# Hand-synchronised five-engine kernel for a long-convolution attention layer fused with a quantised gated FFN, software-pipelined over blocks of four heads

A Trainium2 kernel in raw Bass, reviewed for correctness before it was run.

## The reference

~~~python
import numpy as np
import jax
import jax.numpy as jnp
def _softmax(x, axis=-1):
    return jax.nn.softmax(x, axis=axis)
def _gelu(x):
    return jax.nn.gelu(x, approximate=True)
def _silu(x):
    return jax.nn.silu(x)
def _sigmoid(x):
    return jax.nn.sigmoid(x)
def _layernorm(x, axis=-1, eps=1e-05):
    m = jnp.mean(x, axis=axis, keepdims=True)
    v = jnp.var(x, axis=axis, keepdims=True)
    return (x - m) / jnp.sqrt(v + eps)
def _scatter_add(tgt, idx, src, axis=0):
    return tgt.at[idx].add(src)
def _segment_sum(src, seg, n):
    return jax.ops.segment_sum(src, seg, n)
kernel_name = 'mk_xattn_ffn_d1_seqx_r8_dadb35'
def setup_inputs(seed: int=0):
    np.random.seed(seed)
    _w = jnp.asarray
    def _rec_inputs():
        import jax
        import jax.numpy as jnp
        _rk = jax.random.key(seed)
        x = 0.0003765 + 1 * jax.random.normal(jax.random.fold_in(_rk, 1), (8, 128, 256), jnp.float32)
        _lenS = 128 - jax.random.randint(jax.random.fold_in(_rk, 7), (8,), 0, max(1, 128 // 4) + 1, jnp.int32)
        _lenS2 = 128 - jax.random.randint(jax.random.fold_in(_rk, 8), (8,), 0, max(1, 128 // 4) + 1, jnp.int32)
        _ctx_2048P = jax.random.normal(jax.random.fold_in(_rk, 11), (8, 16, 256), jnp.float32)
        _ctx_2048c = jax.random.dirichlet(jax.random.fold_in(_rk, 511), 0.3 * jnp.ones((16,), jnp.float32), (8, 128))
        _ctx_2048t = jnp.einsum('bsk,bkd->bsd', _ctx_2048c, _ctx_2048P)
        _ctx_2048t = _ctx_2048t * jax.lax.rsqrt(jnp.mean(jnp.square(_ctx_2048t)) + 1e-12) * 0.953939
        ctx_2048 = -0.000292821 + 1.00034 * (_ctx_2048t + 0.3 * jax.random.normal(jax.random.fold_in(_rk, 611), (8, 128, 256), jnp.float32))
        return (x, ctx_2048)
    x, ctx_2048 = _rec_inputs()
    def _L0_xattn_setup():
        import jax, jax.numpy as jnp
        import numpy as np
        key = jax.random.key(seed)
        k1, k2, k3, k4, k5 = jax.random.split(key, 5)
        B, D_MODEL, L = (2, 128, 256)
        HEAD_DIM = 8
        H = D_MODEL // HEAD_DIM
        return {'k': jax.random.normal(k1, (B, D_MODEL, L), dtype=jnp.float32), 'v': jax.random.normal(k2, (B, D_MODEL, L), dtype=jnp.float32), 'q': jax.random.normal(k3, (B, D_MODEL, L), dtype=jnp.float32), 'ssm_kernel': jax.random.normal(k4, (H, L), dtype=jnp.float32), 'D': jax.random.normal(k5, (H,), dtype=jnp.float32), 'head_dim': HEAD_DIM}
    _L0_xattn_all = _L0_xattn_setup()
    _L0_xattn_in = {k: v for k, v in _L0_xattn_all.items() if k in ('ssm_kernel', 'D')}
    del _L0_xattn_all
    def _L0_ffn_setup():
        import jax, jax.numpy as jnp
        import numpy as np
        DIM = 256
        HID = 704
        ZERO_POINT = 128.0
        def _qlinear(x, wq, scale):
            W = (wq.astype(jnp.float32) - ZERO_POINT) * scale[:, None]
            return jnp.einsum('bsd,hd->bsh', x, W)
        key = jax.random.key(seed)
        ks = jax.random.split(key, 7)
        B, S = (4, 256)
        sg = jax.random.uniform(ks[1], (HID,)) * (0.02 / np.sqrt(DIM)) + 0.0001
        su = jax.random.uniform(ks[3], (HID,)) * (0.02 / np.sqrt(DIM)) + 0.0001
        sd = jax.random.uniform(ks[5], (DIM,)) * (0.02 / np.sqrt(HID)) + 0.0001
        return {'x': jax.random.normal(ks[0], (B, S, DIM), dtype=jnp.float32), 'wq_gate': jax.random.randint(ks[2], (HID, DIM), 0, 32, dtype=jnp.int32), 's_gate': sg, 'wq_up': jax.random.randint(ks[4], (HID, DIM), 0, 32, dtype=jnp.int32), 's_up': su, 'wq_down': jax.random.randint(ks[6], (DIM, HID), 0, 32, dtype=jnp.int32), 's_down': sd}
    _L0_ffn_all = _L0_ffn_setup()
    _L0_ffn_in = {k: v for k, v in _L0_ffn_all.items() if k in ('wq_gate', 's_gate', 'wq_up', 's_up', 'wq_down', 's_down')}
    del _L0_ffn_all
    return {'x': x, 'ctx_2048': ctx_2048, 'L0_xattn_ssm_kernel': _L0_xattn_in['ssm_kernel'], 'L0_xattn_D': _L0_xattn_in['D'], 'L0_ffn_wq_gate': _L0_ffn_in['wq_gate'], 'L0_ffn_s_gate': _L0_ffn_in['s_gate'], 'L0_ffn_wq_up': _L0_ffn_in['wq_up'], 'L0_ffn_s_up': _L0_ffn_in['s_up'], 'L0_ffn_wq_down': _L0_ffn_in['wq_down'], 'L0_ffn_s_down': _L0_ffn_in['s_down']}
def reference(x, ctx_2048, L0_xattn_ssm_kernel, L0_xattn_D, L0_ffn_wq_gate, L0_ffn_s_gate, L0_ffn_wq_up, L0_ffn_s_up, L0_ffn_wq_down, L0_ffn_s_down):
    import jax
    import jax.numpy as jnp
    def _L0_xattn_ref(k, v, q, ssm_kernel, D, head_dim):
        import jax, jax.numpy as jnp
        import numpy as np
        B, HD, L = k.shape
        H = HD // head_dim
        fft_size = 2 * L
        k_ = k.reshape(B, H, head_dim, L)
        v_ = v.reshape(B, H, head_dim, L)
        q_ = q.reshape(B, H, head_dim, L)
        kv = jnp.einsum('bhil,bhjl->bijhl', k_, v_)
        kv_f = jnp.fft.rfft(kv, n=fft_size)
        kernel_f = jnp.fft.rfft(ssm_kernel, n=fft_size)
        y = jnp.fft.irfft(kv_f * kernel_f, n=fft_size)[..., :L]
        out = y + kv * D[None, None, None, :, None]
        out = jnp.einsum('bijhl,bhil->bjhl', out, q_)
        out = jnp.transpose(out, (0, 2, 1, 3)).reshape(B, H * head_dim, L)
        return out.astype(k.dtype)
    def _L0_ffn_ref(x, wq_gate, s_gate, wq_up, s_up, wq_down, s_down):
        import jax, jax.numpy as jnp
        import numpy as np
        DIM = 256
        HID = 704
        ZERO_POINT = 128.0
        def _qlinear(x, wq, scale):
            W = (wq.astype(jnp.float32) - ZERO_POINT) * scale[:, None]
            return jnp.einsum('bsd,hd->bsh', x, W)
        gate = _qlinear(x, wq_gate, s_gate)
        gate = jax.nn.silu(gate)
        up = _qlinear(x, wq_up, s_up)
        return _qlinear(gate * up, wq_down, s_down)
    x = x + _L0_xattn_ref(ctx_2048, ctx_2048, _layernorm(x, axis=-1), L0_xattn_ssm_kernel, L0_xattn_D, 8)
    x = x + _L0_ffn_ref(_layernorm(x, axis=-1), L0_ffn_wq_gate, L0_ffn_s_gate, L0_ffn_wq_up, L0_ffn_s_up, L0_ffn_wq_down, L0_ffn_s_down)
    return x
_drawn_inputs = setup_inputs
def setup_inputs(seed=0):
    import zlib
    import numpy as np
    out = dict(_drawn_inputs(seed))
    spreads = {}
    factors = {'L0_ffn_s_gate': 8.0, 'L0_ffn_s_up': 8.0, 'L0_ffn_s_down': 8.0}
    for name, (base, spread) in spreads.items():
        noise = np.random.default_rng([zlib.crc32(name.encode()), seed]).standard_normal(out[name].shape)
        drawn = base * np.exp(spread * noise) if base else spread * noise
        out[name] = jnp.asarray(drawn.astype(out[name].dtype))
    for name, factor in factors.items():
        out[name] = (out[name] * factor).astype(out[name].dtype)
    return out
~~~

## The kernel

A first version; none has passed the check yet.

The kernel runs the whole layer in one raw program of four blocks. GpSimd forms the 36 symmetric k·k channel pairs per head, TensorE convolves them with a Toeplitz matrix built from zero-padded taps (skip weight folded into tap 0), VectorE multiplies by the transposed normalised q, and accumulating transposes sum eight slots back into row layout. The FFN of block i-1 is interleaved with the attention of block i. It uses fp16 high/low splits for gate and up, float32r high/low splits for down, and integer weights kept exact. Counting semaphores indexed by block order every buffer, and the eight PSUM banks are split as four for the convolution, one for transposes and sums, two for gate/up and one for down.

~~~python
from contextlib import ExitStack
import concourse.bass as bass
from concourse import mybir
F32 = mybir.dt.float32
F32R = mybir.dt.float32r
F16 = mybir.dt.float16
I32 = mybir.dt.int32
ALU = mybir.AluOpType
ACT = mybir.ActivationFunctionType
P = 128
B, H, C, L = 8, 16, 8, 256
HID = 704
ZERO_POINT = 128.0
EPS = 1e-5
HALVES = L // P
EXT = C + C // 2
PAIRS = C * (C // 2) + C // 2
COLS = B * PAIRS
TILE_HEADS = P // (B * C)
BLOCK_HEADS = 2 * TILE_HEADS
TILES = H // TILE_HEADS
BLOCKS = H // BLOCK_HEADS
ROWS = 2 * P
CHUNKS = -(-HID // P)
CHANNEL = B * TILE_HEADS
SPARE = 3 * CHANNEL
BACK = 4 * P + SPARE
CROSS = BACK + 3 * (P + SPARE)
TERMS = CROSS + P
SLOT_AT = [0, P, 2 * P, 3 * P, BACK, BACK + P + SPARE, BACK + 2 * (P + SPARE), CROSS]
def view(ap, offset, dims):
    return bass.AP(ap.tensor, ap.offset + offset, [list(ap.ap[0])] + [list(d) for d in dims])
def chunk_size(t):
    return min(P, HID - t * P)
def build(nc, x, ctx_ext, taps, skip, wg_t, s_gate, wu_t, s_up, wd_t, s_down, taps_pad, out):
    with ExitStack() as ctx:
        def sb(name, shape, dt=F32):
            return ctx.enter_context(nc.sbuf_tensor(name, shape, dt))
        def sem(name):
            return ctx.enter_context(nc.semaphore(name))
        x_sb = sb("x_sb", [P, TILES, L])
        k_ext = sb("k_ext", [P, H, HALVES, EXT * B])
        products = sb("products", [P, H, HALVES * COLS])
        toeplitz = sb("toeplitz", [P, BLOCK_HEADS, L])
        taps_sb = sb("taps_sb", [H, P + L])
        skip_sb = sb("skip_sb", [H, 1])
        ident = sb("ident", [P, P])
        q_rows = sb("q_rows", [P, 2, L])
        q_ext = sb("q_ext", [P, 2, TILE_HEADS * HALVES * EXT * B])
        terms = sb("terms", [P, 2, HALVES * TERMS])
        f_rows = sb("f_rows", [P, 2, L])
        f_hi = sb("f_hi", [P, HALVES, ROWS], F16)
        f_lo = sb("f_lo", [P, HALVES, ROWS], F16)
        stats_q = sb("stats_q", [P, TILES, 6])
        moments_q = sb("moments_q", [P, TILES, 2])
        variance_q = sb("variance_q", [P, TILES])
        rstd_q = sb("rstd_q", [P, TILES])
        stats_f = sb("stats_f", [P, 2, 6])
        moments_f = sb("moments_f", [P, 2, 2])
        variance_f = sb("variance_f", [P, 2])
        rstd_f = sb("rstd_f", [P, 2])
        minus_half = sb("minus_half", [P, TILES])
        wg_int = sb("wg_int", [P, HALVES, HID], I32)
        wu_int = sb("wu_int", [P, HALVES, HID], I32)
        wd_int = sb("wd_int", [P, CHUNKS, L], I32)
        wg = sb("wg", [P, HALVES, HID], F16)
        wu = sb("wu", [P, HALVES, HID], F16)
        wd = sb("wd", [P, CHUNKS, L], F32R)
        sg_sb = sb("sg_sb", [P, CHUNKS])
        su_sb = sb("su_sb", [P, CHUNKS])
        sd_sb = sb("sd_sb", [P, L])
        gate_act = sb("gate_act", [P, 2, ROWS])
        hidden = sb("hidden", [P, 2, ROWS])
        h_hi = sb("h_hi", [P, 3, ROWS], F32R)
        h_lo = sb("h_lo", [P, 3, ROWS], F32R)
        ffn_out = sb("ffn_out", [P, 2, L])
        BANK = 512
        conv = [ctx.enter_context(nc.psum_tensor(f"conv{n}", [P, 2 * BANK], F32)) for n in range(2)]
        HALF0 = BANK - COLS
        turn = ctx.enter_context(nc.psum_tensor("turn", [P, 2, L], F32))
        gate_up = [ctx.enter_context(nc.psum_tensor(f"gate_up{n}", [P, 2, ROWS], F32)) for n in range(2)]
        down = ctx.enter_context(nc.psum_tensor("down", [P, 2, L], F32))
        taps_loaded = sem("taps_loaded")
        taps_zeroed = sem("taps_zeroed")
        taps_ready = sem("taps_ready")
        taps_stored = sem("taps_stored")
        toeplitz_loaded = [sem(f"toeplitz_loaded{s}") for s in range(BLOCK_HEADS)]
        x0_loaded, x_loaded = sem("x0_loaded"), sem("x_loaded")
        k0_loaded, k_loaded = sem("k0_loaded"), sem("k_loaded")
        w_loaded = sem("w_loaded")
        w_ready = sem("w_ready")
        ident_zeroed, ident_ready = sem("ident_zeroed"), sem("ident_ready")
        products_ready = sem("products_ready")
        conv_done = sem("conv_done")
        half_ready = sem("half_ready")
        q_stats = sem("q_stats")
        q_moments = sem("q_moments")
        q_variance = sem("q_variance")
        q_rstd = sem("q_rstd")
        q_normed = sem("q_normed")
        q_turned = sem("q_turned")
        q_ready = sem("q_ready")
        terms_ready = sem("terms_ready")
        summed = sem("summed")
        x1_steps = sem("x1_steps")
        f_rstd = sem("f_rstd")
        f_normed = sem("f_normed")
        f_turned = sem("f_turned")
        f_hi_ready = sem("f_hi_ready")
        f_lo_ready = sem("f_lo_ready")
        gate_up_done = sem("gate_up_done")
        gate_act_ready = sem("gate_act_ready")
        hidden_ready = sem("hidden_ready")
        h_hi_ready = sem("h_hi_ready")
        h_lo_ready = sem("h_lo_ready")
        chunk_down = sem("chunk_down")
        out_scaled = sem("out_scaled")
        out_ready = sem("out_ready")
        out_stored = sem("out_stored")
        def wait(eng, semaphore, per_block, block, offset):
            if isinstance(block, int):
                if per_block * block + offset > 0:
                    eng.wait_ge(semaphore, per_block * block + offset)
            else:
                assert per_block + offset >= 0
                eng.wait_ge(semaphore, block * per_block + offset)
        block = ctx.enter_context(nc.Block())
        @block.sync
        def _(sp):
            def load_toeplitz(i, s):
                src = bass.AP(taps_pad.tensor, (i * BLOCK_HEADS + s) * (P + L) + 1, [[1, P], [1, L]])
                sp.dma_start(toeplitz[:, s, :], src).then_inc(toeplitz_loaded[s], 16)
            def store(i, r):
                wait(sp, out_ready, 2, i, r + 1)
                sp.dma_start(out_at(i, r), x_at(i, r)).then_inc(out_stored, 16)
            def out_at(i, r):
                return out[bass.ds((i * 2 + r) * P, P), :]
            def x_at(i, r):
                return x_sb[:, bass.ds(i * 2 + r, 1), :]
            sp.dma_start(taps_sb[:, P:], taps).then_inc(taps_loaded, 16)
            sp.dma_start(skip_sb[:, :], skip).then_inc(taps_loaded, 16)
            sp.dma_start(k_ext[:, 0:BLOCK_HEADS], ctx_ext[:, 0:BLOCK_HEADS]).then_inc(k0_loaded, 16)
            sp.dma_start(x_sb[:, 0:2, :], x[0:ROWS, :].rearrange("(t p) l -> p t l", p=P)).then_inc(x0_loaded, 16)
            sp.wait_ge(taps_ready, 1)
            sp.dma_start(taps_pad, taps_sb[:, :]).then_inc(taps_stored, 16)
            sp.wait_ge(taps_stored, 16)
            for s in range(BLOCK_HEADS):
                load_toeplitz(0, s)
            sp.dma_start(k_ext[:, BLOCK_HEADS:], ctx_ext[:, BLOCK_HEADS:]).then_inc(k_loaded, 16)
            sp.dma_start(wg_int[:, :, :], wg_t.rearrange("(c p) n -> p c n", p=P)).then_inc(w_loaded, 16)
            sp.dma_start(wu_int[:, :, :], wu_t.rearrange("(c p) n -> p c n", p=P)).then_inc(w_loaded, 16)
            full = (CHUNKS - 1) * P
            sp.dma_start(wd_int[:, 0:CHUNKS - 1, :], wd_t[0:full, :].rearrange("(t p) n -> p t n", p=P)).then_inc(w_loaded, 16)
            sp.dma_start(wd_int[0:HID - full, CHUNKS - 1, :], wd_t[full:HID, :]).then_inc(w_loaded, 16)
            sp.dma_start(sg_sb[:, :], s_gate).then_inc(w_loaded, 16)
            sp.dma_start(su_sb[:, :], s_up).then_inc(w_loaded, 16)
            sp.dma_start(sd_sb[:, :], s_down.partition_broadcast(P)).then_inc(w_loaded, 16)
            sp.dma_start(x_sb[:, 2:TILES, :], x[ROWS:, :].rearrange("(t p) l -> p t l", p=P)).then_inc(x_loaded, 16)
            def reload(i):
                for s in range(BLOCK_HEADS):
                    wait(sp, conv_done, BLOCK_HEADS, i, s + 1)
                    load_toeplitz(i + 1, s)
            reload(0)
            with sp.Fori(1, BLOCKS - 1) as i:
                reload(i)
                store(i - 1, 0)
                store(i - 1, 1)
            for i in range(BLOCKS - 2, BLOCKS):
                store(i, 0)
                store(i, 1)
            sp.wait_ge(out_stored, 16 * TILES)
        @block.gpsimd
        def _(pool):
            nc.gpsimd.memset(minus_half[:, :], -0.5).then_inc(half_ready, 1)
            nc.gpsimd.memset(ident[:, :], 0.0).then_inc(ident_zeroed, 1)
            pool.wait_ge(half_ready, 1)
            pool.wait_ge(ident_zeroed, 1)
            nc.gpsimd.affine_select(out=ident[:, :], in_=ident[:, :], compare_op=ALU.not_equal, fill=1.0,
                                    base=0, pattern=[[-1, P]], channel_multiplier=1).then_inc(ident_ready, 1)
            def multiply_pairs(n):
                k = k_ext[:, bass.ds(n, 1)]
                o = products[:, bass.ds(n, 1)]
                nc.gpsimd.tensor_tensor(
                    view(o, 0, [[COLS, HALVES], [C * B, 4], [1, C * B]]),
                    view(k, 0, [[EXT * B, HALVES], [0, 4], [1, C * B]]),
                    view(k, 0, [[EXT * B, HALVES], [B, 4], [1, C * B]]), ALU.mult)
                nc.gpsimd.tensor_tensor(
                    view(o, 4 * C * B, [[COLS, HALVES], [1, 4 * B]]),
                    view(k, 0, [[EXT * B, HALVES], [1, 4 * B]]),
                    view(k, 4 * B, [[EXT * B, HALVES], [1, 4 * B]]), ALU.mult).then_inc(products_ready, 1)
            def root(base, power, result, done):
                nc.gpsimd.tensor_tensor(result, base, power, ALU.pow).then_inc(done, 1)
            def root_q(tiles, count):
                pool.wait_ge(q_variance, count)
                root(variance_q[:, tiles], minus_half[:, tiles], rstd_q[:, tiles], q_rstd)
            def root_f(i, r):
                wait(pool, x1_steps, 8, i, 4 * r + 4)
                wait(pool, f_normed, 2, i, r - 1)
                root(variance_f[:, r:r + 1], minus_half[:, 0:1], rstd_f[:, r:r + 1], f_rstd)
            def low_hidden(i, t):
                m = chunk_size(t)
                wait(pool, h_hi_ready, CHUNKS, i, t + 1)
                wait(pool, chunk_down, CHUNKS, i, t - 2)
                nc.gpsimd.tensor_tensor(h_lo[0:m, t % 3, :], hidden[0:m, t % 2, :], h_hi[0:m, t % 3, :],
                                        ALU.subtract).then_inc(h_lo_ready, 1)
            def add_ffn(i, r):
                x1 = x_sb[:, bass.ds(i * 2 + r, 1), :]
                wait(pool, out_scaled, 2, i, r + 1)
                nc.gpsimd.tensor_tensor(x1, x1, ffn_out[:, r:r + 1, :], ALU.add).then_inc(out_ready, 1)
            def step(i, attention, ffn, more):
                following = 4 * i + 4
                if ffn:
                    root_f(i - 1, 1)
                if more:
                    multiply_pairs(following)
                if ffn:
                    low_hidden(i - 1, 0)
                    low_hidden(i - 1, 1)
                if attention:
                    root_f(i, 0)
                if more:
                    multiply_pairs(following + 1)
                if ffn:
                    low_hidden(i - 1, 2)
                    low_hidden(i - 1, 3)
                if more:
                    multiply_pairs(following + 2)
                if ffn:
                    low_hidden(i - 1, 4)
                    low_hidden(i - 1, 5)
                if more:
                    multiply_pairs(following + 3)
                if ffn:
                    add_ffn(i - 1, 0)
                    add_ffn(i - 1, 1)
            pool.wait_ge(k0_loaded, 16)
            multiply_pairs(0)
            multiply_pairs(1)
            root_q(slice(0, 2), 1)
            multiply_pairs(2)
            multiply_pairs(3)
            root_q(slice(2, TILES), 2)
            pool.wait_ge(k_loaded, 16)
            step(0, True, False, True)
            with pool.Fori(1, BLOCKS - 1) as i:
                step(i, True, True, True)
            step(BLOCKS - 1, True, True, False)
            step(BLOCKS, False, True, False)
        @block.scalar
        def _(act):
            def evict_q(i):
                for r in range(2):
                    wait(act, q_turned, 2, i, r + 1)
                    wait(act, terms_ready, BLOCK_HEADS, i, 2 * r + 2 - BLOCK_HEADS)
                    o, src = q_ext[:, r, :], turn[:, 1, :]
                    half, head = EXT * B, HALVES * EXT * B
                    nc.scalar.activation(
                        view(o, 0, [[head, TILE_HEADS], [half, HALVES], [1, C * B]]),
                        view(src, 0, [[1, TILE_HEADS], [P, HALVES], [TILE_HEADS, C * B]]), ACT.Copy)
                    last = nc.scalar.activation(
                        view(o, C * B, [[head, TILE_HEADS], [half, HALVES], [1, 4 * B]]),
                        view(src, 0, [[1, TILE_HEADS], [P, HALVES], [TILE_HEADS, 4 * B]]), ACT.Copy)
                    last.then_inc(q_ready, 1)
            def evict_f(r, i):
                wait(act, f_turned, 2, i, r + 1)
                nc.scalar.activation(f_hi[:, :, r * P:(r + 1) * P],
                                     turn[:, 1, :].rearrange("p (c n) -> p c n", c=HALVES),
                                     ACT.Copy).then_inc(f_hi_ready, 1)
            def gate(i, t):
                m = chunk_size(t)
                wait(act, gate_up_done, CHUNKS, i, t + 1)
                wait(act, hidden_ready, CHUNKS, i, t - 1)
                nc.scalar.activation(gate_act[0:m, t % 2, :], gate_up[t % 2][0:m, 0, :], ACT.Silu,
                                     scale=sg_sb[0:m, t:t + 1]).then_inc(gate_act_ready, 1)
            def hidden_high(i, t):
                m = chunk_size(t)
                wait(act, hidden_ready, CHUNKS, i, t + 1)
                wait(act, chunk_down, CHUNKS, i, t - 2)
                nc.scalar.activation(h_hi[0:m, t % 3, :], hidden[0:m, t % 2, :], ACT.Copy).then_inc(h_hi_ready, 1)
            def convert_weights():
                act.wait_ge(w_loaded, 7 * 16)
                nc.scalar.activation(wg[:, :, :], wg_int[:, :, :], ACT.Copy, bias=-ZERO_POINT)
                nc.scalar.activation(wu[:, :, :], wu_int[:, :, :], ACT.Copy, bias=-ZERO_POINT)
                nc.scalar.activation(wd[:, 0:CHUNKS - 1, :], wd_int[:, 0:CHUNKS - 1, :], ACT.Copy, bias=-ZERO_POINT)
                m = chunk_size(CHUNKS - 1)
                nc.scalar.activation(wd[0:m, CHUNKS - 1, :], wd_int[0:m, CHUNKS - 1, :], ACT.Copy,
                                     bias=-ZERO_POINT).then_inc(w_ready, 1)
            def step(i, attention, ffn):
                if attention:
                    evict_q(i)
                if ffn:
                    evict_f(0, i - 1)
                    evict_f(1, i - 1)
                    for t in range(CHUNKS):
                        gate(i - 1, t)
                        if t >= 1:
                            hidden_high(i - 1, t - 1)
                    hidden_high(i - 1, CHUNKS - 1)
            step(0, True, False)
            convert_weights()
            with act.Fori(1, BLOCKS) as i:
                step(i, True, True)
            step(BLOCKS, False, True)
        @block.vector
        def _(dve):
            dve.memset(taps_sb[:, 0:P], 0.0).then_inc(taps_zeroed, 1)
            dve.wait_ge(taps_loaded, 32)
            dve.wait_ge(taps_zeroed, 1)
            dve.tensor_tensor(taps_sb[:, P:P + 1], taps_sb[:, P:P + 1], skip_sb[:, :], ALU.add).then_inc(taps_ready, 1)
            def tile_of(i, r):
                return x_sb[:, bass.ds(i * 2 + r, 1), :].rearrange("p t l -> p (t l)")
            def variances_q(tiles, count):
                for t in tiles:
                    last = dve.bn_stats(stats_q[:, t, :], x_sb[:, t, :])
                last.then_inc(q_stats, 1)
                dve.wait_ge(q_stats, count)
                for t in tiles:
                    last = dve.bn_aggr(moments_q[:, t, :], stats_q[:, t, :])
                last.then_inc(q_moments, 1)
                dve.wait_ge(q_moments, count)
                dve.tensor_scalar(variance_q[:, tiles[0]:tiles[-1] + 1],
                                  view(moments_q[:, tiles[0], :], 1, [[2, len(tiles)]]), EPS, None,
                                  ALU.add).then_inc(q_variance, 1)
            def norm_q(i):
                for r in range(2):
                    tile = bass.ds(i * 2 + r, 1)
                    wait(dve, q_turned, 2, i, r - 1)
                    dve.tensor_scalar(q_rows[:, r, :], tile_of(i, r),
                                      moments_q[:, tile, 0:1].rearrange("p t c -> p (t c)"), rstd_q[:, tile],
                                      ALU.subtract, ALU.mult).then_inc(q_normed, 1)
            def add_attention(i, r):
                x1 = tile_of(i, r)
                wait(dve, summed, 2, i, r + 1)
                dve.tensor_tensor(x1, x1, turn[:, 0, :], ALU.add).then_inc(x1_steps, 1)
                wait(dve, x1_steps, 8, i, 4 * r + 1)
                dve.bn_stats(stats_f[:, r, :], x1).then_inc(x1_steps, 1)
                wait(dve, x1_steps, 8, i, 4 * r + 2)
                dve.bn_aggr(moments_f[:, r, :], stats_f[:, r, :]).then_inc(x1_steps, 1)
                wait(dve, x1_steps, 8, i, 4 * r + 3)
                dve.tensor_scalar(variance_f[:, r:r + 1], moments_f[:, r, 1:2], EPS, None,
                                  ALU.add).then_inc(x1_steps, 1)
            def norm_f(i, r):
                wait(dve, f_rstd, 2, i, r + 1)
                wait(dve, f_turned, 2, i, r - 1)
                dve.tensor_scalar(f_rows[:, r, :], tile_of(i, r), moments_f[:, r, 0:1], rstd_f[:, r:r + 1],
                                  ALU.subtract, ALU.mult).then_inc(f_normed, 1)
            def multiply_terms(i, s):
                r, h = s // TILE_HEADS, s % TILE_HEADS
                wait(dve, conv_done, BLOCK_HEADS, i, s + 1)
                if h == 0:
                    wait(dve, q_ready, 2, i, r + 1)
                    wait(dve, summed, 2, i, r - 1)
                y = conv[s % 2][:, :]
                q = q_ext[:, r, :]
                z = terms[:, r, :]
                half = EXT * B
                q0 = h * HALVES * half
                to = TILE_HEADS
                dve.tensor_tensor(view(z, h, [[TERMS, HALVES], [P, 4], [to, C * B]]),
                                  view(y, HALF0, [[COLS, HALVES], [C * B, 4], [1, C * B]]),
                                  view(q, q0, [[half, HALVES], [B, 4], [1, C * B]]), ALU.mult)
                dve.tensor_tensor(view(z, h + BACK + CHANNEL,
                                       [[TERMS, HALVES], [P + SPARE + CHANNEL, 3], [to, C * B]]),
                                  view(y, HALF0 + C * B, [[COLS, HALVES], [C * B, 3], [1, C * B]]),
                                  view(q, q0, [[half, HALVES], [0, 3], [1, C * B]]), ALU.mult)
                dve.tensor_tensor(view(z, h + BACK - 2 * CHANNEL,
                                       [[TERMS, HALVES], [P + SPARE + CHANNEL, 3], [to, 3 * B]]),
                                  view(y, HALF0 + (C + 5) * B, [[COLS, HALVES], [C * B, 3], [1, 3 * B]]),
                                  view(q, q0 + 5 * B, [[half, HALVES], [0, 3], [1, 3 * B]]), ALU.mult)
                dve.tensor_tensor(view(z, h + CROSS, [[TERMS, HALVES], [4 * CHANNEL, 2], [to, 4 * B]]),
                                  view(y, HALF0 + 4 * C * B, [[COLS, HALVES], [0, 2], [1, 4 * B]]),
                                  view(q, q0 + 4 * B, [[half, HALVES], [4 * B, 2], [1, 4 * B]]),
                                  ALU.mult).then_inc(terms_ready, 1)
            def low_f(i, r):
                wait(dve, f_hi_ready, 2, i, r + 1)
                dve.tensor_tensor(f_lo[:, :, r * P:(r + 1) * P],
                                  turn[:, 1, :].rearrange("p (c n) -> p c n", c=HALVES),
                                  f_hi[:, :, r * P:(r + 1) * P], ALU.subtract).then_inc(f_lo_ready, 1)
            def hidden_units(i, t):
                m = chunk_size(t)
                wait(dve, gate_act_ready, CHUNKS, i, t + 1)
                wait(dve, h_lo_ready, CHUNKS, i, t - 1)
                dve.scalar_tensor_tensor(out=hidden[0:m, t % 2, :], in0=gate_up[t % 2][0:m, 1, :],
                                         scalar=su_sb[0:m, t:t + 1], in1=gate_act[0:m, t % 2, :],
                                         op0=ALU.mult, op1=ALU.mult).then_inc(hidden_ready, 1)
            def scale_out(i):
                wait(dve, chunk_down, CHUNKS, i, CHUNKS)
                for r in range(2):
                    wait(dve, out_ready, 2, i, r - 1)
                    dve.tensor_tensor(ffn_out[:, r, :], down[:, r, :], sd_sb[:, :],
                                      ALU.mult).then_inc(out_scaled, 1)
            def step(i, attention, ffn):
                if attention:
                    norm_q(i)
                if ffn:
                    add_attention(i - 1, 1)
                    low_f(i - 1, 0)
                    norm_f(i - 1, 1)
                if attention:
                    multiply_terms(i, 0)
                if ffn:
                    low_f(i - 1, 1)
                if attention:
                    multiply_terms(i, 1)
                if ffn:
                    hidden_units(i - 1, 0)
                    hidden_units(i - 1, 1)
                if attention:
                    multiply_terms(i, 2)
                    add_attention(i, 0)
                if ffn:
                    hidden_units(i - 1, 2)
                    hidden_units(i - 1, 3)
                if attention:
                    norm_f(i, 0)
                    multiply_terms(i, 3)
                if ffn:
                    hidden_units(i - 1, 4)
                    hidden_units(i - 1, 5)
                    scale_out(i - 1)
            dve.wait_ge(x0_loaded, 16)
            variances_q(range(0, 2), 1)
            dve.wait_ge(x_loaded, 16)
            variances_q(range(2, TILES), 2)
            dve.wait_ge(q_rstd, 1)
            step(0, True, False)
            dve.wait_ge(q_rstd, 2)
            with dve.Fori(1, BLOCKS) as i:
                step(i, True, True)
            step(BLOCKS, False, True)
        @block.tensor
        def _(pe):
            def turn_q(i, r):
                wait(pe, q_normed, 2, i, r + 1)
                if r == 0:
                    wait(pe, f_lo_ready, 2, i, -2)
                    wait(pe, q_ready, 2, i, 0)
                else:
                    wait(pe, q_ready, 2, i, r)
                for c in range(HALVES):
                    last = nc.tensor.transpose(turn[:, 1, c * P:(c + 1) * P],
                                               q_rows[:, r, c * P:(c + 1) * P], ident[:, :])
                last.then_inc(q_turned, 1)
            def turn_f(i, r, q_blocks):
                wait(pe, f_normed, 2, i, r + 1)
                if r == 0:
                    wait(pe, q_ready, 2, q_blocks, 0)
                else:
                    wait(pe, f_lo_ready, 2, i, r)
                for c in range(HALVES):
                    last = nc.tensor.transpose(turn[:, 1, c * P:(c + 1) * P],
                                               f_rows[:, r, c * P:(c + 1) * P], ident[:, :])
                last.then_inc(f_turned, 1)
            def convolve(i, s):
                wait(pe, products_ready, BLOCK_HEADS, i, s + 1)
                wait(pe, toeplitz_loaded[s], 16, i, 16)
                wait(pe, terms_ready, BLOCK_HEADS, i, s - 1)
                y = conv[s % 2]
                halves = [products[:, bass.ds(i * BLOCK_HEADS + s, 1), c * COLS:(c + 1) * COLS]
                          .rearrange("p h n -> p (h n)") for c in range(HALVES)]
                within, across = toeplitz[:, s, 0:P], toeplitz[:, s, P:L]
                nc.tensor.matmul(y[:, HALF0:BANK], within, halves[0], start=True, stop=True)
                nc.tensor.matmul(y[:, BANK:BANK + COLS], within, halves[1], start=True, stop=False)
                nc.tensor.matmul(y[:, BANK:BANK + COLS], across, halves[0], start=False,
                                 stop=True).then_inc(conv_done, 1)
            def sum_terms(i, r):
                wait(pe, terms_ready, BLOCK_HEADS, i, 2 * r + 2)
                wait(pe, x1_steps, 8, i, 4 * r - 3)
                z = terms[:, r, :]
                for c in range(HALVES):
                    for slot in range(C):
                        cols = view(z, c * TERMS + SLOT_AT[slot], [[1, P]])
                        last = nc.tensor.matmul(turn[:, 0, c * P:(c + 1) * P], cols, ident[:, :],
                                                is_transpose=True, start=(slot == 0), stop=(slot == C - 1))
                last.then_inc(summed, 1)
            def gates(i, t):
                m = chunk_size(t)
                if t == 0:
                    wait(pe, f_lo_ready, 2, i, 2)
                wait(pe, hidden_ready, CHUNKS, i, t - 1)
                for n, w in enumerate((wg, wu)):
                    for c in range(HALVES):
                        for part in (f_hi, f_lo):
                            last = nc.tensor.matmul(gate_up[t % 2][0:m, n, :], w[:, c, t * P:t * P + m],
                                                    part[:, c, :], start=(c == 0 and part is f_hi),
                                                    stop=(c == HALVES - 1 and part is f_lo))
                last.then_inc(gate_up_done, 1)
            def downs(i, t):
                m = chunk_size(t)
                wait(pe, h_lo_ready, CHUNKS, i, t + 1)
                if t == 0:
                    wait(pe, out_scaled, 2, i, 0)
                for r in range(2):
                    for part in (h_hi, h_lo):
                        last = nc.tensor.matmul(down[:, r, :], part[0:m, t % 3, r * P:(r + 1) * P], wd[0:m, t, :],
                                                start=(t == 0 and r == 0 and part is h_hi),
                                                stop=(t == CHUNKS - 1 and part is h_lo), skip_group_check=True)
                last.then_inc(chunk_down, 1)
            def step(i, attention, ffn):
                if attention:
                    turn_q(i, 0)
                    convolve(i, 0)
                    turn_q(i, 1)
                if ffn:
                    sum_terms(i - 1, 1)
                    turn_f(i - 1, 0, i + 1 if attention else i)
                if attention:
                    convolve(i, 1)
                if ffn:
                    turn_f(i - 1, 1, None)
                    gates(i - 1, 0)
                    gates(i - 1, 1)
                if attention:
                    sum_terms(i, 0)
                    convolve(i, 2)
                if ffn:
                    downs(i - 1, 0)
                    gates(i - 1, 2)
                    downs(i - 1, 1)
                    gates(i - 1, 3)
                if attention:
                    convolve(i, 3)
                if ffn:
                    downs(i - 1, 2)
                    gates(i - 1, 4)
                    downs(i - 1, 3)
                    gates(i - 1, 5)
                    downs(i - 1, 4)
                    downs(i - 1, 5)
            pe.wait_ge(ident_ready, 1)
            step(0, True, False)
            pe.wait_ge(w_ready, 1)
            with pe.Fori(1, BLOCKS) as i:
                step(i, True, True)
            step(BLOCKS, False, True)
def kernel(x, ctx_2048, L0_xattn_ssm_kernel, L0_xattn_D, L0_ffn_wq_gate, L0_ffn_s_gate, L0_ffn_wq_up,
           L0_ffn_s_up, L0_ffn_wq_down, L0_ffn_s_down):
    import numpy as np
    import concourse.bacc as bacc
    from concourse.bass_utils import run_bass_kernel_spmd
    rows = np.asarray(x).reshape(B, TILES, TILE_HEADS, C, L).transpose(1, 3, 0, 2, 4).reshape(TILES * P, L)
    k = np.asarray(ctx_2048).reshape(B, H, C, HALVES, P)[..., ::-1].transpose(4, 1, 3, 2, 0)
    k = np.concatenate([k, k[:, :, :, :4]], axis=3).reshape(P, H, HALVES, EXT * B)
    def columns(s):
        padded = np.zeros(CHUNKS * P, np.asarray(s).dtype)
        padded[:HID] = np.asarray(s)
        return padded.reshape(CHUNKS, P).T
    arrays = {
        "x": rows,
        "ctx_ext": k,
        "taps": np.asarray(L0_xattn_ssm_kernel),
        "skip": np.asarray(L0_xattn_D).reshape(H, 1),
        "wg_t": np.asarray(L0_ffn_wq_gate).T,
        "s_gate": columns(L0_ffn_s_gate),
        "wu_t": np.asarray(L0_ffn_wq_up).T,
        "s_up": columns(L0_ffn_s_up),
        "wd_t": np.asarray(L0_ffn_wq_down).T,
        "s_down": np.asarray(L0_ffn_s_down),
    }
    arrays = {name: np.ascontiguousarray(a) for name, a in arrays.items()}
    nc = bacc.Bacc("TRN2", target_bir_lowering=False, num_devices=1)
    args = [nc.dram_tensor(name, a.shape, mybir.dt.from_np(a.dtype), kind="ExternalInput").ap()
            for name, a in arrays.items()]
    taps_pad = nc.dram_tensor("taps_pad", (H, P + L), F32).ap()
    out = nc.dram_tensor("out", (H * B * C, L), F32, kind="ExternalOutput").ap()
    build(nc, *args, taps_pad, out)
    got = run_bass_kernel_spmd(nc, [arrays], core_ids=[0]).results[0]["out"]
    return np.asarray(got).reshape(TILES, C, B, TILE_HEADS, L).transpose(2, 0, 3, 1, 4).reshape(B, H * C, L)
~~~

## The check

The check is the build for the chip, then a run in the instruction-level simulator with its race detector on. The run must end, and the outputs must be finite and agree with the reference within bounds. The ways it can end:

A. it passes
B. a data race: two accesses to the same memory (SBUF, PSUM or DRAM) that nothing orders, a PSUM bank conflict among them
C. a semaphore race: a wait that different increments can meet, or an increment or clear that is not ordered with a wait and can change what the wait sees
D. deadlock or hang: instructions wait on each other for ever, whether the build finds the cycle, the simulator stops, or the run times out
E. NaN or inf turns up in an output or on the way
F. wrong values: finite, but they differ from the reference by more than the check allows
G. a read of memory that was never written or still holds another tile's data, or an access out of bounds
H. the build refuses the kernel: no space, an operand or instruction that the hardware rules do not allow, or a check of the builder such as low-precision accumulation
I. the chip stops the program with an error

## The review, before the run

**PSUM layout.** `conv` takes 2×2 banks, `turn` one, `gate_up` two and `down` one, eight in total. `turn` is `[P, 2, L]` fp32, exactly 2 KiB. `turn[:, 0, :]` (term sums, read by VectorE) and `turn[:, 1, :]` (q and f transposes, read by ScalarE and VectorE) are therefore one bank on the same partitions. The Trainium skill's PSUM page says that two engines on one bank and quadrant collide even at disjoint columns, so ordering is needed per bank.

**`turn`, the least trusted place.**
- In step i TensorE runs `turn_q(i, 1)` and then `sum_terms(i - 1, 1)`. The second waits for `terms_ready` ≥ 4i and `x1_steps` ≥ 8(i-1)+1.
- Both counts come from VectorE's step i-1, before `norm_q(i)`, so they are already met. Meanwhile ScalarE's `evict_q(i)` with r=1 is released by `q_turned` 2i+2 and reads `turn[:, 1, :]`.
- The matching wait, `wait(pe, q_ready, 2, q_blocks, 0)`, sits in `turn_f`, one call too late. TensorE writes the bank while ScalarE reads it.
- Step 0 has the same gap. `sum_terms(0, 0)` needs `terms_ready` 2, which implies only `q_ready` 1, so `evict_q(0)` r=1 is unordered with it.
- `turn_f(i - 1, 0)` waits for `f_normed` 2(i-1)+1 and `q_ready`. Neither covers `add_attention(i - 1, 1)`, which reads `turn[:, 0, :]` after the preceding sum.
- By bytes alone every pair is ordered. `turn_q(i, 0)` against `add_attention(i-1, 0)` is ordered even by bank, through `q_normed`.

**Other PSUM.**
- `convolve` waits for `terms_ready` 4i+s-1, which is the release of s-2.
- `gates(t)` waits for `hidden_ready` t-1, and `hidden_units` follows `gate_act_ready`, so ScalarE and VectorE do not overlap there.
- `down` uses one start for the bank, and r=1 begins on cleared bits. `downs` waits for `out_scaled` 2i. Safe.

**SBUF reuse.** All of these match their last reader:
- `q_rows` waits for `q_turned` 2i+r-1, and `q_ext` for `terms_ready` 4i+2r-2.
- `terms` waits for `summed` 2i+r-1, and `f_rows` for `f_turned`.
- `hidden` waits for `h_lo_ready` t-1. `h_hi` and `h_lo` wait for `chunk_down` t-2 on three buffers.
- `ffn_out` waits for `out_ready` 2i+r-1. `toeplitz[s]` waits for `conv_done` 4i+s+1.
- Same-engine reads after writes on VectorE go through `x1_steps`, `q_stats` and `q_moments`.

**Semaphores.** Each compute semaphore has one incrementing engine. DMA waits take full totals (32, 112, 128) or one transfer in flight per `toeplitz_loaded[s]`. No wait can be met by the wrong increment.

**Deadlock.** Tracing step 0, a middle step and step 4 over all engines gives no cycle. The doubt is a negative register wait. The helper asserts `per_block + offset >= 0`, which assumes a block of at least 1, but FFN calls pass `i - 1`, which is 0 on the first trip. `gate` then waits for -1, and `low_hidden` and `hidden_high` for -2. An unsigned comparison would hang; a signed one passes at once.

**Indices.**
- Reversed k with `toeplitz[p, j] = taps[p + j - 127]` gives taps[j-m]. The last index is 383 of 384.
- Backward terms land at (a+d)·16 in slot 4+e, and the wrap at (a+d-8)·16. Spill stays in the 48 spare columns, and no two writes overlap.
- Slots 4 to 6 are fully covered. The cross slot uses q up to channel 11 of 12.
- The last chunk uses 64 partitions everywhere. No unwritten read found.

**Numerics.** Weights -128 to -97 are exact in fp16. The high/low splits keep near-fp32 precision. Accumulating fp32 `is_transpose` matmuls is plausible: the same PSUM page reports that an fp32 transpose sets the written bits.

**Build.** `store` copies `[P, 1, L]` into `[P, L]`, and GpSimd uses `ALU.pow`. Either might be refused. Each VectorE instruction has at most one PSUM tensor input.

The unordered bank sharing in `turn` needs only a bank-aware race detector to be reported. A byte-only detector would let it through.

A 0.22, B 0.52, C 0.01, D 0.10, E 0.01, F 0.05, G 0.01, H 0.07, I 0.01

Forecast: B

## The result

The version failed with a data race.

~~~text
PsumBankConflict: PSUM bank conflict (core 0): PE WRITE(turn) and the earlier Activation READ(turn) both use PSUM bank 4, partitions 0-31, and nothing orders them: the earlier instruction is Activation instruction #4 and engine PE is only synchronized with Activation instructions through #2. Two engines may not access one 2048-byte PSUM bank within the same 32-partition quadrant at the same time, reads included and whether or not their bytes overlap (here partitions 0-127 on Activation and 0-127 on PE): the bank is one single-ported RAM per partition and the hardware does not arbitrate. On trn2 the NEFF runs to completion and NRT reports TRAINIUM_NC_ERROR_TYPE_PSUM_COLLISION (NRT_EXEC_COMPLETED_WITH_ERR, code 1004), a colliding read can return corrupted data and a colliding Activation or DVE write is mostly dropped; measured for every pairing of a PE write, an Activation read or write and a DVE read or write in one block, clean across quadrants and across banks. Order the two with a semaphore wait, or put them on different banks. (neuron-cc's scheduler fences such pairs, in a pass concourse does not run; Tile serializes the accesses to each PSUM bank.)
Prior Instruction I-476 : ACT Activation out=[dt.float32@q_ext_set+448:[[768, 128], [96, 4], [1, 32]]] in=[dt.float32@turn_set+256:[[512, 128], [1, 2], [128, 2], [2, 32]], 0, 1, 0] func=ActivationFunctionType.Copy  update:S[q_ready]++1
Current Instruction I-920 :  PE Matmult wait:S[terms_ready]>=2 out=[dt.float32@turn_set:[[512, 128], [1, 128]]] in=[dt.float32@ident_set:[[128, 128], [1, 128]], dt.float32@terms_set:[[4864, 128], [1, 128]]] start_tensor_calc=True stop_tensor_calc=False is_transpose=True tile_size=(128, 128) tile_position=(0, 0) 
~~~

## The repair

A later version passed the same check. Against the failing version:

~~~diff
--- before.py
+++ after.py
@@ -77,7 +77,7 @@
         BANK = 512
         conv = [ctx.enter_context(nc.psum_tensor(f"conv{n}", [P, 2 * BANK], F32)) for n in range(2)]
         HALF0 = BANK - COLS
-        turn = ctx.enter_context(nc.psum_tensor("turn", [P, 2, L], F32))
+        sums = ctx.enter_context(nc.psum_tensor("sums", [P, BANK], F32))
         gate_up = [ctx.enter_context(nc.psum_tensor(f"gate_up{n}", [P, 2, ROWS], F32)) for n in range(2)]
         down = ctx.enter_context(nc.psum_tensor("down", [P, 2, L], F32))
         taps_loaded = sem("taps_loaded")
@@ -114,6 +114,7 @@
         h_hi_ready = sem("h_hi_ready")
         h_lo_ready = sem("h_lo_ready")
         chunk_down = sem("chunk_down")
+        waited = sem("waited")
         out_scaled = sem("out_scaled")
         out_ready = sem("out_ready")
         out_stored = sem("out_stored")
@@ -122,8 +123,9 @@
                 if per_block * block + offset > 0:
                     eng.wait_ge(semaphore, per_block * block + offset)
             else:
-                assert per_block + offset >= 0
                 eng.wait_ge(semaphore, block * per_block + offset)
+        def wait_place(eng, semaphore, per_block, block, offset):
+            wait(eng, semaphore, per_block, block, offset if isinstance(block, int) else max(offset, 0))
         block = ctx.enter_context(nc.Block())
         @block.sync
         def _(sp):
@@ -200,7 +202,7 @@
             def low_hidden(i, t):
                 m = chunk_size(t)
                 wait(pool, h_hi_ready, CHUNKS, i, t + 1)
-                wait(pool, chunk_down, CHUNKS, i, t - 2)
+                wait_place(pool, chunk_down, CHUNKS, i, t - 2)
                 nc.gpsimd.tensor_tensor(h_lo[0:m, t % 3, :], hidden[0:m, t % 2, :], h_hi[0:m, t % 3, :],
                                         ALU.subtract).then_inc(h_lo_ready, 1)
             def add_ffn(i, r):
@@ -248,11 +250,11 @@
             step(BLOCKS, False, True, False)
         @block.scalar
         def _(act):
-            def evict_q(i):
-                for r in range(2):
+            def evict_q(i, r):
+                if True:
                     wait(act, q_turned, 2, i, r + 1)
                     wait(act, terms_ready, BLOCK_HEADS, i, 2 * r + 2 - BLOCK_HEADS)
-                    o, src = q_ext[:, r, :], turn[:, 1, :]
+                    o, src = q_ext[:, r, :], down[:, 0, :]
                     half, head = EXT * B, HALVES * EXT * B
                     nc.scalar.activation(
                         view(o, 0, [[head, TILE_HEADS], [half, HALVES], [1, C * B]]),
@@ -264,18 +266,18 @@
             def evict_f(r, i):
                 wait(act, f_turned, 2, i, r + 1)
                 nc.scalar.activation(f_hi[:, :, r * P:(r + 1) * P],
-                                     turn[:, 1, :].rearrange("p (c n) -> p c n", c=HALVES),
+                                     down[:, 0, :].rearrange("p (c n) -> p c n", c=HALVES),
                                      ACT.Copy).then_inc(f_hi_ready, 1)
             def gate(i, t):
                 m = chunk_size(t)
                 wait(act, gate_up_done, CHUNKS, i, t + 1)
-                wait(act, hidden_ready, CHUNKS, i, t - 1)
+                wait_place(act, hidden_ready, CHUNKS, i, t - 1)
                 nc.scalar.activation(gate_act[0:m, t % 2, :], gate_up[t % 2][0:m, 0, :], ACT.Silu,
                                      scale=sg_sb[0:m, t:t + 1]).then_inc(gate_act_ready, 1)
             def hidden_high(i, t):
                 m = chunk_size(t)
                 wait(act, hidden_ready, CHUNKS, i, t + 1)
-                wait(act, chunk_down, CHUNKS, i, t - 2)
+                wait_place(act, chunk_down, CHUNKS, i, t - 2)
                 nc.scalar.activation(h_hi[0:m, t % 3, :], hidden[0:m, t % 2, :], ACT.Copy).then_inc(h_hi_ready, 1)
             def convert_weights():
                 act.wait_ge(w_loaded, 7 * 16)
@@ -287,10 +289,13 @@
                                      bias=-ZERO_POINT).then_inc(w_ready, 1)
             def step(i, attention, ffn):
                 if attention:
-                    evict_q(i)
+                    evict_q(i, 0)
                 if ffn:
                     evict_f(0, i - 1)
                     evict_f(1, i - 1)
+                if attention:
+                    evict_q(i, 1)
+                if ffn:
                     for t in range(CHUNKS):
                         gate(i - 1, t)
                         if t >= 1:
@@ -328,13 +333,16 @@
                     dve.tensor_scalar(q_rows[:, r, :], tile_of(i, r),
                                       moments_q[:, tile, 0:1].rearrange("p t c -> p (t c)"), rstd_q[:, tile],
                                       ALU.subtract, ALU.mult).then_inc(q_normed, 1)
+            def wait_apart(semaphore, per_block, i, offset):
+                wait(dve, semaphore, per_block, i, offset)
+                dve.sem_inc(waited, 1)
             def add_attention(i, r):
                 x1 = tile_of(i, r)
                 wait(dve, summed, 2, i, r + 1)
-                dve.tensor_tensor(x1, x1, turn[:, 0, :], ALU.add).then_inc(x1_steps, 1)
-                wait(dve, x1_steps, 8, i, 4 * r + 1)
+                dve.tensor_tensor(x1, x1, sums[:, 0:L], ALU.add).then_inc(x1_steps, 1)
+                wait_apart(x1_steps, 8, i, 4 * r + 1)
                 dve.bn_stats(stats_f[:, r, :], x1).then_inc(x1_steps, 1)
-                wait(dve, x1_steps, 8, i, 4 * r + 2)
+                wait_apart(x1_steps, 8, i, 4 * r + 2)
                 dve.bn_aggr(moments_f[:, r, :], stats_f[:, r, :]).then_inc(x1_steps, 1)
                 wait(dve, x1_steps, 8, i, 4 * r + 3)
                 dve.tensor_scalar(variance_f[:, r:r + 1], moments_f[:, r, 1:2], EPS, None,
@@ -374,19 +382,19 @@
             def low_f(i, r):
                 wait(dve, f_hi_ready, 2, i, r + 1)
                 dve.tensor_tensor(f_lo[:, :, r * P:(r + 1) * P],
-                                  turn[:, 1, :].rearrange("p (c n) -> p c n", c=HALVES),
+                                  down[:, 0, :].rearrange("p (c n) -> p c n", c=HALVES),
                                   f_hi[:, :, r * P:(r + 1) * P], ALU.subtract).then_inc(f_lo_ready, 1)
             def hidden_units(i, t):
                 m = chunk_size(t)
                 wait(dve, gate_act_ready, CHUNKS, i, t + 1)
-                wait(dve, h_lo_ready, CHUNKS, i, t - 1)
+                wait_place(dve, h_lo_ready, CHUNKS, i, t - 1)
                 dve.scalar_tensor_tensor(out=hidden[0:m, t % 2, :], in0=gate_up[t % 2][0:m, 1, :],
                                          scalar=su_sb[0:m, t:t + 1], in1=gate_act[0:m, t % 2, :],
                                          op0=ALU.mult, op1=ALU.mult).then_inc(hidden_ready, 1)
             def scale_out(i):
                 wait(dve, chunk_down, CHUNKS, i, CHUNKS)
                 for r in range(2):
-                    wait(dve, out_ready, 2, i, r - 1)
+                    wait_place(dve, out_ready, 2, i, r - 1)
                     dve.tensor_tensor(ffn_out[:, r, :], down[:, r, :], sd_sb[:, :],
                                       ALU.mult).then_inc(out_scaled, 1)
             def step(i, attention, ffn):
@@ -430,27 +438,29 @@
             step(BLOCKS, False, True)
         @block.tensor
         def _(pe):
-            def turn_q(i, r):
+            def transpose_rows(rows, r, done):
+                for c in range(HALVES):
+                    last = nc.tensor.transpose(down[:, 0, c * P:(c + 1) * P], rows[:, r, c * P:(c + 1) * P],
+                                               ident[:, :])
+                last.then_inc(done, 1)
+            def turn_q(i, r, ffn):
                 wait(pe, q_normed, 2, i, r + 1)
                 if r == 0:
-                    wait(pe, f_lo_ready, 2, i, -2)
-                    wait(pe, q_ready, 2, i, 0)
+                    wait(pe, out_scaled, 2, i, -2)
+                elif ffn:
+                    wait(pe, f_lo_ready, 2, i, 0)
                 else:
-                    wait(pe, q_ready, 2, i, r)
-                for c in range(HALVES):
-                    last = nc.tensor.transpose(turn[:, 1, c * P:(c + 1) * P],
-                                               q_rows[:, r, c * P:(c + 1) * P], ident[:, :])
-                last.then_inc(q_turned, 1)
-            def turn_f(i, r, q_blocks):
+                    wait(pe, q_ready, 2, i, 1)
+                transpose_rows(q_rows, r, q_turned)
+            def turn_f(i, r, attention):
                 wait(pe, f_normed, 2, i, r + 1)
-                if r == 0:
-                    wait(pe, q_ready, 2, q_blocks, 0)
+                if r == 1:
+                    wait(pe, f_lo_ready, 2, i, 1)
+                elif attention:
+                    wait(pe, q_ready, 2, i, 3)
                 else:
-                    wait(pe, f_lo_ready, 2, i, r)
-                for c in range(HALVES):
-                    last = nc.tensor.transpose(turn[:, 1, c * P:(c + 1) * P],
-                                               f_rows[:, r, c * P:(c + 1) * P], ident[:, :])
-                last.then_inc(f_turned, 1)
+                    wait(pe, out_scaled, 2, i, 0)
+                transpose_rows(f_rows, r, f_turned)
             def convolve(i, s):
                 wait(pe, products_ready, BLOCK_HEADS, i, s + 1)
                 wait(pe, toeplitz_loaded[s], 16, i, 16)
@@ -470,14 +480,14 @@
                 for c in range(HALVES):
                     for slot in range(C):
                         cols = view(z, c * TERMS + SLOT_AT[slot], [[1, P]])
-                        last = nc.tensor.matmul(turn[:, 0, c * P:(c + 1) * P], cols, ident[:, :],
+                        last = nc.tensor.matmul(sums[:, c * P:(c + 1) * P], cols, ident[:, :],
                                                 is_transpose=True, start=(slot == 0), stop=(slot == C - 1))
                 last.then_inc(summed, 1)
             def gates(i, t):
                 m = chunk_size(t)
                 if t == 0:
                     wait(pe, f_lo_ready, 2, i, 2)
-                wait(pe, hidden_ready, CHUNKS, i, t - 1)
+                wait_place(pe, hidden_ready, CHUNKS, i, t - 1)
                 for n, w in enumerate((wg, wu)):
                     for c in range(HALVES):
                         for part in (f_hi, f_lo):
@@ -485,11 +495,11 @@
                                                     part[:, c, :], start=(c == 0 and part is f_hi),
                                                     stop=(c == HALVES - 1 and part is f_lo))
                 last.then_inc(gate_up_done, 1)
-            def downs(i, t):
+            def downs(i, t, attention):
                 m = chunk_size(t)
                 wait(pe, h_lo_ready, CHUNKS, i, t + 1)
-                if t == 0:
-                    wait(pe, out_scaled, 2, i, 0)
+                if t == 0 and attention:
+                    wait(pe, q_ready, 2, i, 4)
                 for r in range(2):
                     for part in (h_hi, h_lo):
                         last = nc.tensor.matmul(down[:, r, :], part[0:m, t % 3, r * P:(r + 1) * P], wd[0:m, t, :],
@@ -498,35 +508,37 @@
                 last.then_inc(chunk_down, 1)
             def step(i, attention, ffn):
                 if attention:
-                    turn_q(i, 0)
                     convolve(i, 0)
-                    turn_q(i, 1)
+                    turn_q(i, 0, ffn)
                 if ffn:
                     sum_terms(i - 1, 1)
-                    turn_f(i - 1, 0, i + 1 if attention else i)
+                    turn_f(i - 1, 0, attention)
                 if attention:
                     convolve(i, 1)
                 if ffn:
-                    turn_f(i - 1, 1, None)
+                    turn_f(i - 1, 1, attention)
                     gates(i - 1, 0)
+                if attention:
+                    turn_q(i, 1, ffn)
+                if ffn:
                     gates(i - 1, 1)
                 if attention:
                     sum_terms(i, 0)
                     convolve(i, 2)
                 if ffn:
-                    downs(i - 1, 0)
+                    downs(i - 1, 0, attention)
                     gates(i - 1, 2)
-                    downs(i - 1, 1)
+                    downs(i - 1, 1, attention)
                     gates(i - 1, 3)
                 if attention:
                     convolve(i, 3)
                 if ffn:
-                    downs(i - 1, 2)
+                    downs(i - 1, 2, attention)
                     gates(i - 1, 4)
-                    downs(i - 1, 3)
+                    downs(i - 1, 3, attention)
                     gates(i - 1, 5)
-                    downs(i - 1, 4)
-                    downs(i - 1, 5)
+                    downs(i - 1, 4, attention)
+                    downs(i - 1, 5, attention)
             pe.wait_ge(ident_ready, 1)
             step(0, True, False)
             pe.wait_ge(w_ready, 1)
~~~

## Why

The fault is bank sharing in `turn`, declared as `psum_tensor("turn", [P, 2, L], F32)`. One partition holds 2 × 256 × 4 = 2048 bytes, exactly one PSUM bank. TensorE sums terms into `turn[:, 0, :]`, while ScalarE reads transposed q from `turn[:, 1, :]`. The bytes differ, but the bank and the quadrants are the same.

The message can be counted out in step 0.
- `evict_q(0)` issues two activations for each r. A row of `q_ext` is 2 × 2 × 96 = 384 elements, so the reported output `q_ext_set+448` is 384 + 64: r=1, second activation. That is Activation instruction #4, and its input `turn_set+256` is `turn[:, 1, :]`.
- TensorE runs `turn_q(0, 0)`, `convolve(0, 0)`, `turn_q(0, 1)`, `convolve(0, 1)` and `sum_terms(0, 0)`. The reported Matmult writes `turn_set` with `start_tensor_calc=True`, so it is the first matmul of `sum_terms(0, 0)`.
- Its terms wait is `terms_ready` ≥ 2. The `x1_steps` value would be -3, so the helper skips it.
- `multiply_terms(0, 0)` waited for `q_ready` 1, which is activation #2. `multiply_terms(0, 1)` has h=1 and adds no `q_ready` wait.
- TensorE therefore knows ScalarE only "through #2". Activations #3 and #4 are released by `q_turned` 2, before the sum, and nothing makes the sum wait for them.

The code has the same defect elsewhere, though the tool stopped at the first report. `sum_terms(i - 1, 1)` is unordered with `evict_q(i)` r=1. `turn_f(i - 1, 0)` is unordered with the read of `turn[:, 0, :]` in `add_attention(i - 1, 1)`. That VectorE read is also unordered with the ScalarE reads of `turn[:, 1, :]` in `evict_q(i)` r=1 and `evict_f(0, i - 1)`, and two reads collide as well.

The repair gives the sums their own bank, `sums` of `[P, BANK]`. Only `sum_terms` writes it and only `add_attention` reads it, already ordered by `summed` and `x1_steps`. This removes all of these pairs and is a cure, since the two accesses of each pair no longer share a bank.

All eight banks were already taken, so this is paid for by moving q and f transposes into `down[:, 0, :]`. That creates new sharing, so these changes belong to the cure:
- `turn_q` r=0 waits for `out_scaled` 2i-2, the end of the previous FFN's `scale_out`. For r=1 in a step with an FFN it waits for `f_lo_ready` 2i, the last reader of the f transposes.
- `turn_f(i - 1, 0)` waits for `q_ready` 2(i-1)+3 = 2i+1, so `evict_q(i, 0)` is done. In the last step it waits for `out_scaled`.
- `downs` at t=0, in a step with attention, waits for `q_ready` 2(i-1)+4 = 2i+2, so `evict_q(i, 1)` is done before accumulation starts.
- `evict_q` is split and `turn_q(i, 1)` moved behind `gates(i - 1, 0)`, so ScalarE and TensorE visit the bank in one order, q0, f0, f1, q1, and TensorE's downs follow.

Other edits do not touch this conflict. `if True:` and the factoring into `transpose_rows` do not change the order, and `convolve(i, 0)` moving ahead of `turn_q` is not needed for it.

`wait_place` clamps waits that were negative when the block is 0, such as 6·0 - 2. Whether those would have failed is not settled: the reported write lies before TensorE's loop.

`waited` is incremented by `wait_apart`, and no wait on it appears in the code. What it is for is not shown. The assert removed from `wait` evidently did not stop the build, as the failing version reached the simulator.

For the reported pair alone, a `q_ready` ≥ 2 wait before `sum_terms(0, 0)` would order it (not run). The other pairs would remain.

## On a chip

It can do harm on a chip when the two accesses overlap in time: the Trainium skill's PSUM page says a TensorE write and a ScalarE read of one bank and quadrant collide even at disjoint columns, that the run ends with status 1004, and that the read mostly returns wrong data, here the transposed q. The tool message names the same collision and status, and says that a colliding read can return corrupted data. Whether the timing of step 0 makes them overlap on hardware is not shown.

## The review in hindsight

The review was right about the outcome and the reported pair; it did not list the unordered ScalarE and VectorE reads of `turn`. The deciding step was to size `turn` as "exactly 2 KiB" and so require order "per bank" instead of per byte. Following that, it wrote "`sum_terms(0, 0)` needs `terms_ready` 2, which implies only `q_ready` 1, so `evict_q(0)` r=1 is unordered with it", which is the reported pair and the reported synchronisation state.

It gave the loop form first and step 0 second, while the tool met step 0. That is a matter of order only.

Its build doubts about `store` and `ALU.pow` are closed by the repair, which passed with those lines unchanged. Its doubt about negative register waits is not settled by the failing run; the repair clamps them.

## What to carry to other kernels

Work out the bytes per partition of every PSUM tensor, and when two engines use one 2048-byte bank, order them per bank and quadrant, even if their columns are disjoint and even if one side, or both, only reads. For each engine that touches the bank, write down the last instruction of the other engines that each wait proves complete, starting with the prologue step. When a repair moves data to another bank, repeat the count there, because the new sharing needs its own ordering and may need a new instruction order.
